# Two-layer graph convolution plus edge-attributed message passing, written as one hand-synchronised five-engine kernel with software-pipelined loops

A Trainium2 kernel in raw Bass, reviewed for correctness before it was run.

## The reference

~~~python
import numpy as np
import jax
import jax.numpy as jnp
def _softmax(x, axis=-1):
    return jax.nn.softmax(x, axis=axis)
def _gelu(x):
    return jax.nn.gelu(x, approximate=True)
def _silu(x):
    return jax.nn.silu(x)
def _sigmoid(x):
    return jax.nn.sigmoid(x)
def _layernorm(x, axis=-1, eps=1e-05):
    m = jnp.mean(x, axis=axis, keepdims=True)
    v = jnp.var(x, axis=axis, keepdims=True)
    return (x - m) / jnp.sqrt(v + eps)
def _scatter_add(tgt, idx, src, axis=0):
    return tgt.at[idx].add(src)
def _segment_sum(src, seg, n):
    return jax.ops.segment_sum(src, seg, n)
kernel_name = 'mk_gnn_preln_d2_gnn_r64_f84491'
def setup_inputs(seed: int=0):
    np.random.seed(seed)
    _w = jnp.asarray
    def _rec_inputs():
        import jax
        import jax.numpy as jnp
        _gk = jax.random.key(seed)
        x = -0.0001006 + 1 * jax.random.normal(jax.random.fold_in(_gk, 1), (100000, 96), jnp.float32)
        src = jax.random.randint(jax.random.fold_in(_gk, 2), (50000,), 0, 100000, jnp.int32)
        dst = jnp.minimum((100000 * jax.random.uniform(jax.random.fold_in(_gk, 3), (50000,)) ** 2.0).astype(jnp.int32), 99999)
        _o = jnp.argsort(dst, stable=True)
        src = src[_o]
        dst = dst[_o]
        edge_attr_96 = 5.93493e-05 + 1.00006 * jax.random.normal(jax.random.fold_in(_gk, 11), (50000, 96), jnp.float32)
        return (x, src, dst, edge_attr_96)
    x, src, dst, edge_attr_96 = _rec_inputs()
    def _L0_gnn_setup():
        import jax, jax.numpy as jnp
        import numpy as np
        N_NODES = 50000
        N_EDGES = 12500
        D = 96
        LN_EPS = 1e-05
        def _layer(h, src, dst, norm, n_nodes, W, b, g, be):
            h = h @ W
            msg = h[src] * norm[:, None]
            h = jax.ops.segment_sum(msg, dst, num_segments=n_nodes) + b
            h = jnp.tanh(h)
            mu = jnp.mean(h, axis=-1, keepdims=True)
            var = jnp.mean(jnp.square(h - mu), axis=-1, keepdims=True)
            h = (h - mu) * jax.lax.rsqrt(var + LN_EPS)
            return h * g + be
        key = jax.random.key(seed)
        ks = jax.random.split(key, 4)
        x = jax.random.normal(ks[0], (N_NODES, D), dtype=jnp.float32)
        edge_index = jax.random.randint(ks[1], (2, N_EDGES), 0, N_NODES, dtype=jnp.int64)
        scale = 1.0 / np.sqrt(D)
        W0 = jax.random.normal(ks[2], (D, D), dtype=jnp.float32) * scale
        W1 = jax.random.normal(ks[3], (D, D), dtype=jnp.float32) * scale
        b0 = jnp.zeros((D,), jnp.float32)
        b1 = jnp.zeros((D,), jnp.float32)
        g0 = jnp.ones((D,), jnp.float32)
        g1 = jnp.ones((D,), jnp.float32)
        be0 = jnp.zeros((D,), jnp.float32)
        be1 = jnp.zeros((D,), jnp.float32)
        return {'x': x, 'edge_index': edge_index, 'W0': W0, 'b0': b0, 'g0': g0, 'be0': be0, 'W1': W1, 'b1': b1, 'g1': g1, 'be1': be1}
    _L0_gnn_all = _L0_gnn_setup()
    _L0_gnn_in = {k: v for k, v in _L0_gnn_all.items() if k in ('W0', 'b0', 'g0', 'be0', 'W1', 'b1', 'g1', 'be1')}
    del _L0_gnn_all
    def _L1_gnn_setup():
        import jax, jax.numpy as jnp
        import numpy as np
        N_NODES = 50000
        N_EDGES = 12500
        DIM = 96
        key = jax.random.key(seed)
        k = jax.random.split(key, 6)
        x = jax.random.normal(k[0], (N_NODES, DIM), dtype=jnp.float32)
        edge_index = jax.random.randint(k[1], (2, N_EDGES), 0, N_NODES, dtype=jnp.int64)
        edge_attr = jax.random.normal(k[2], (N_EDGES, DIM), dtype=jnp.float32)
        scale = 1.0 / np.sqrt(DIM)
        W1 = jax.random.normal(k[3], (DIM, DIM), dtype=jnp.float32) * scale
        b1 = jnp.zeros((DIM,), dtype=jnp.float32)
        W2 = jax.random.normal(k[4], (DIM, DIM), dtype=jnp.float32) * scale
        b2 = jnp.zeros((DIM,), dtype=jnp.float32)
        return {'x': x, 'edge_index': edge_index, 'edge_attr': edge_attr, 'W1': W1, 'b1': b1, 'W2': W2, 'b2': b2}
    _L1_gnn_all = _L1_gnn_setup()
    _L1_gnn_in = {k: v for k, v in _L1_gnn_all.items() if k in ('W1', 'b1', 'W2', 'b2')}
    del _L1_gnn_all
    return {'x': x, 'src': src, 'dst': dst, 'edge_attr_96': edge_attr_96, 'L0_gnn_W0': _L0_gnn_in['W0'], 'L0_gnn_b0': _L0_gnn_in['b0'], 'L0_gnn_g0': _L0_gnn_in['g0'], 'L0_gnn_be0': _L0_gnn_in['be0'], 'L0_gnn_W1': _L0_gnn_in['W1'], 'L0_gnn_b1': _L0_gnn_in['b1'], 'L0_gnn_g1': _L0_gnn_in['g1'], 'L0_gnn_be1': _L0_gnn_in['be1'], 'L1_gnn_W1': _L1_gnn_in['W1'], 'L1_gnn_b1': _L1_gnn_in['b1'], 'L1_gnn_W2': _L1_gnn_in['W2'], 'L1_gnn_b2': _L1_gnn_in['b2']}
def reference(x, src, dst, edge_attr_96, L0_gnn_W0, L0_gnn_b0, L0_gnn_g0, L0_gnn_be0, L0_gnn_W1, L0_gnn_b1, L0_gnn_g1, L0_gnn_be1, L1_gnn_W1, L1_gnn_b1, L1_gnn_W2, L1_gnn_b2):
    import jax
    import jax.numpy as jnp
    def _L0_gnn_ref(x, edge_index, W0, b0, g0, be0, W1, b1, g1, be1):
        import jax, jax.numpy as jnp
        import numpy as np
        N_NODES = 50000
        N_EDGES = 12500
        D = 96
        LN_EPS = 1e-05
        def _layer(h, src, dst, norm, n_nodes, W, b, g, be):
            h = h @ W
            msg = h[src] * norm[:, None]
            h = jax.ops.segment_sum(msg, dst, num_segments=n_nodes) + b
            h = jnp.tanh(h)
            mu = jnp.mean(h, axis=-1, keepdims=True)
            var = jnp.mean(jnp.square(h - mu), axis=-1, keepdims=True)
            h = (h - mu) * jax.lax.rsqrt(var + LN_EPS)
            return h * g + be
        n = x.shape[0]
        loops = jnp.arange(n, dtype=edge_index.dtype)
        src = jnp.concatenate([edge_index[0], loops])
        dst = jnp.concatenate([edge_index[1], loops])
        deg = jax.ops.segment_sum(jnp.ones(src.shape, x.dtype), dst, num_segments=n)
        dis = jax.lax.rsqrt(deg)
        norm = dis[src] * dis[dst]
        h = _layer(x, src, dst, norm, n, W0, b0, g0, be0)
        h = _layer(h, src, dst, norm, n, W1, b1, g1, be1)
        return h
    def _L1_gnn_ref(x, edge_index, edge_attr, W1, b1, W2, b2):
        import jax, jax.numpy as jnp
        import numpy as np
        N_NODES = 50000
        N_EDGES = 12500
        DIM = 96
        src = edge_index[0]
        dst = edge_index[1]
        msg = jax.nn.relu(x[src] + edge_attr)
        aggr = jax.ops.segment_sum(msg, dst, num_segments=x.shape[0])
        h = x + aggr
        h = jax.nn.relu(h @ W1 + b1) @ W2 + b2
        return x + jax.nn.relu(h)
    edge_index = jnp.stack([src, dst])
    h = jnp.maximum(_layernorm(x, axis=-1), 0.0)
    x = x + _L0_gnn_ref(h, edge_index, L0_gnn_W0, L0_gnn_b0, L0_gnn_g0, L0_gnn_be0, L0_gnn_W1, L0_gnn_b1, L0_gnn_g1, L0_gnn_be1)
    h = jnp.maximum(_layernorm(x, axis=-1), 0.0)
    x = x + _L1_gnn_ref(h, edge_index, edge_attr_96, L1_gnn_W1, L1_gnn_b1, L1_gnn_W2, L1_gnn_b2)
    return x
_drawn_inputs = setup_inputs
def setup_inputs(seed=0):
    import zlib
    import numpy as np
    out = dict(_drawn_inputs(seed))
    spreads = {'L0_gnn_b0': (0.0, 0.1),
     'L0_gnn_g0': (1.0, 0.2),
     'L0_gnn_be0': (0.0, 0.1),
     'L0_gnn_b1': (0.0, 0.1),
     'L0_gnn_g1': (1.0, 0.2),
     'L0_gnn_be1': (0.0, 0.1),
     'L1_gnn_b1': (0.0, 0.388),
     'L1_gnn_b2': (0.0, 0.1)}
    factors = {}
    for name, (base, spread) in spreads.items():
        noise = np.random.default_rng([zlib.crc32(name.encode()), seed]).standard_normal(out[name].shape)
        drawn = base * np.exp(spread * noise) if base else spread * noise
        out[name] = jnp.asarray(drawn.astype(out[name].dtype))
    for name, factor in factors.items():
        out[name] = (out[name] * factor).astype(out[name].dtype)
    return out
~~~

## The kernel

A first version; none has passed the check yet.

The kernel counts in-degrees with one-hot matmuls. It then keeps a pre-scaled feature `table` and a self-loop-seeded `accum` in DRAM and runs three gather, combine and scatter-add passes over 50000 edges. Edges go in groups of 500: an equality matrix sums messages that share a destination, the first such edge adds the sum into `accum`, and the others add into spare rows. Between passes, dense phases do scale, transpose, projection, tanh, layer norm and residual on 1024-row blocks. A helper, `steps`, gives each engine a prologue, a register loop and an epilogue, with per-slot semaphores.

~~~python
from contextlib import ExitStack
import concourse.bass as bass
from concourse import mybir
def gnn_kernel(nc, x, src, dst, edge_attr, w0, b0, g0, be0, w1, b1, g1, be1, mw1, mb1, mw2, mb2, out):
    fp32, fp16, bf16, i32 = mybir.dt.float32, mybir.dt.float16, mybir.dt.bfloat16, mybir.dt.int32
    ALU = mybir.AluOpType
    ACT = mybir.ActivationFunctionType
    ds = bass.ds
    N, D = x.shape
    E = src.shape[0]
    P, S = 128, 8
    BLOCK = P * S
    BLOCKS = -(-N // BLOCK)
    PADDED = BLOCKS * BLOCK
    TAIL_P = (N - (BLOCKS - 1) * BLOCK) // S
    EP, U = 125, 4
    PER_P = E // EP
    GROUP = EP * U
    GROUPS = PER_P // U
    SPARE = PADDED
    COLS = BLOCKS * S
    HALF = COLS // 2
    EPS = 1e-5
    assert EP * PER_P == E and GROUPS * U == PER_P and TAIL_P * S == N - (BLOCKS - 1) * BLOCK
    assert BLOCKS % 2 == 0 and GROUPS % 2 == 0 and HALF <= 512
    table = nc.dram_tensor("table", (PADDED, D), fp32, kind="Internal").ap()
    accum = nc.dram_tensor("accum", (PADDED + GROUP, D), fp32, kind="Internal").ap()
    skip = nc.dram_tensor("skip", (PADDED, D), fp32, kind="Internal").ap()
    dst_rows = nc.dram_tensor("dst_rows", (GROUPS, GROUP), fp32, kind="Internal").ap()
    def rows(t, blk, parts=P):
        return t[ds(blk * BLOCK, parts * S), :].rearrange("(p s) d -> p (s d)", s=S)
    def steps(eng, count, unroll, base, stages, peel=0):
        lags = [lag for lag, _ in stages]
        lo, hi = min(lags), max(lags)
        first = max(-(-hi // unroll), peel)
        last = (count - 1 + lo) // unroll
        def run(turn, at, k0):
            for j in range(unroll):
                for lag, stage in stages:
                    slot, q = (j - lag) % unroll, (j - lag) // unroll
                    if k0 is None:
                        n = at + q if q else at
                        stage(n, slot, n * unroll + (slot - base * unroll))
                    elif 0 <= k0 + j - lag < count:
                        stage(turn + base + q, slot, k0 + j - lag)
        for turn in range(lo // unroll, first):
            run(turn, None, turn * unroll)
        with eng.Fori(base + first, base + last) as at:
            run(None, at, None)
        for turn in range(last, -(-(count + hi) // unroll)):
            run(turn, None, turn * unroll)
    ctx = ExitStack()
    with ctx:
        def sb(name, shape, dt=fp32):
            return ctx.enter_context(nc.sbuf_tensor(name, shape, dt))
        def sbs(name, n, shape, dt=fp32):
            return [sb(f"{name}{i}", shape, dt) for i in range(n)]
        def sem(name):
            return ctx.enter_context(nc.semaphore(name))
        def sems(name, n=2):
            return [sem(f"{name}{i}") for i in range(n)]
        ident = sb("ident", [P, P])
        neg_half = sb("neg_half", [P, 1])
        w0a, w1a, mw2a = (sb(n, [D + 1, D]) for n in ("w0a", "w1a", "mw2a"))
        mw1s = sb("mw1s", [D, D])
        mb1s = sb("mb1s", [D, 1])
        gains = [sb("gain0", [P, D]), sb("gain1", [P, D])]
        shifts = [sb("shift0", [P, D]), sb("shift1", [P, D])]
        dis = sb("dis", [P, COLS])
        deg = sb("deg", [P, COLS])
        src_i = sb("src_i", [EP, PER_P], i32)
        dst_i = sb("dst_i", [EP, PER_P], i32)
        dst_f = sb("dst_f", [EP, PER_P])
        dst_sp = sb("dst_sp", [EP, PER_P])
        row_i = sb("row_i", [EP, PER_P], i32)
        part_i = sb("part_i", [EP, PER_P], i32)
        high_i = sb("high_i", [EP, PER_P], i32)
        low_i = sb("low_i", [EP, PER_P], i32)
        part_f = sb("part_f", [EP, PER_P])
        col_f = sb("col_f", [EP, PER_P])
        count_up = sb("count_up", [EP, COLS], fp16)
        hot = sbs("hot", 2, [EP, U, P + COLS], bf16)
        spare_f = sb("spare_f", [EP, U])
        place = sb("place", [EP, GROUP])
        before = sb("before", [EP, U, GROUP])
        zeros = sb("zeros", [EP, U * D])
        src_slot = sbs("src_slot", 2, [EP, U], i32)
        row_slot = sbs("row_slot", 2, [EP, U], i32)
        dst_row = sbs("dst_row", 2, [P, GROUP])
        same = sbs("same", 2, [EP, U, GROUP])
        junk = sb("junk", [EP, U, GROUP], bf16)
        earlier = sbs("earlier", 2, [EP, U])
        chosen = sbs("chosen", 2, [EP, U])
        got = sbs("got", 2, [EP, U, D])
        attr = sbs("attr", 2, [EP, U, D])
        message = sbs("message", 2, [EP, U, D])
        summed = sbs("summed", 2, [EP, U, D])
        x_in = sbs("x_in", 4, [P, S, D])
        a_in = sbs("a_in", 2, [P, S, D])
        scaled = sbs("scaled", 2, [P, S, D])
        turned = sbs("turned", 2, [D + 1, BLOCK])
        hidden = sbs("hidden", 2, [D + 1, BLOCK])
        tanhs = sbs("tanhs", 2, [P, S, D])
        normed = sbs("normed", 2, [P, S, D])
        gained = sbs("gained", 2, [P, S, D])
        shifted = sbs("shifted", 2, [P, S, D])
        x1 = sbs("x1", 2, [P, S, D])
        h_out = sbs("h_out", 4, [P, S, D])
        x_plus_h = sbs("x_plus_h", 2, [P, S, D])
        stats = sbs("stats", 4, [P, S, 6])
        mean2, mdiff, m2sum, mdiff2, var, rstd, ln_a, ln_b = (
            sbs(n, 4, [P, S]) for n in ("mean2", "mdiff", "m2sum", "mdiff2", "var", "rstd", "ln_a", "ln_b"))
        dis_slot = sbs("dis_slot", 2, [P, S])
        stats2 = sbs("stats2_", 2, [P, S, 6])
        mean2b, mdiffb, m2sumb, mdiff2b, varb, rstdb, ln_a2, ln_b2 = (
            sbs(n, 2, [P, S]) for n in ("mean2b", "mdiffb", "m2sumb", "mdiff2b", "varb", "rstdb", "ln_a2", "ln_b2"))
        ps = [ctx.enter_context(nc.psum_tensor(f"ps{i}", [P, 2, 512], fp32)) for i in range(4)]
        HS = S // 2 * D
        edges_in = sem("edges_in")
        weights_in = sem("weights_in")
        spare_zeroed = sem("spare_zeroed")
        consts_ready = sem("consts_ready")
        fill = sem("fill")
        ones_ready = sem("ones_ready")
        index_ready = sem("index_ready")
        index_step = sem("index_step")
        dst_rows_out = sem("dst_rows_out")
        hot_ready = sems("hot_ready")
        hot_used = sems("hot_used")
        deg_counted = sem("deg_counted")
        deg_ready = sem("deg_ready")
        dis_ready = sem("dis_ready")
        p0_x = sems("p0_x", 4)
        p0_step = sems("p0_step", 4)
        p0_var = sems("p0_var", 4)
        p0_rstd = sems("p0_rstd", 4)
        p0_ab = sems("p0_ab", 4)
        p0_applied = sems("p0_applied", 4)
        p0_stored = sems("p0_stored", 4)
        c_in, c_scaled, c_turned, c_evicted, c_mm, c_tanh = (
            sems(n) for n in ("c_in", "c_scaled", "c_turned", "c_evicted", "c_mm", "c_tanh"))
        c_step, c_var, c_rstd, c_ab, c_applied, c_gained, c_out, c_stored = (
            sems(n) for n in ("c_step", "c_var", "c_rstd", "c_ab", "c_applied", "c_gained", "c_out", "c_stored"))
        d_x, d_shifted, d_x1, d_step, d_var, d_rstd, d_ab, d_skip, d_skip_stored = (
            sems(n) for n in ("d_x", "d_shifted", "d_x1", "d_step", "d_var", "d_rstd", "d_ab", "d_skip", "d_skip_stored"))
        m_in, m_skip, m_turned, m_evicted, m_mm1, m_hidden, m_mm2, m_out, m_stored = (
            sems(n) for n in ("m_in", "m_skip", "m_turned", "m_evicted", "m_mm1", "m_hidden", "m_mm2", "m_out", "m_stored"))
        e_begun = sem("e_begun")
        e_row, e_same, e_rows, e_step, e_src, e_got, e_mm, e_summed, e_added, e_attr, e_msg = (
            sems(n) for n in ("e_row", "e_same", "e_rows", "e_step", "e_src", "e_got", "e_mm", "e_summed",
                              "e_added", "e_attr", "e_msg"))
        BT = BLOCKS // 2
        GT = GROUPS // 2
        P0_USES = [len(range(j, BLOCKS, 4)) for j in range(4)]
        def scatters_done(eng, r):
            for j in range(2):
                eng.wait_ge(e_added[j], 16 * U * GT * (r + 1))
        block = ctx.enter_context(nc.Block())
        @block.sync
        def _(sp):
            sp.dma_start(dst_i[:, :], dst.rearrange("(p c) -> p c", p=EP)).then_inc(edges_in, 16)
            sp.dma_start(src_i[:, :], src.rearrange("(p c) -> p c", p=EP)).then_inc(edges_in, 16)
            for tile, w, b in ((w0a, w0, b0), (w1a, w1, b1), (mw2a, mw2, mb2)):
                sp.dma_start(tile[0:D, :], w).then_inc(weights_in, 16)
                sp.dma_start(tile[D:D + 1, :], b.rearrange("(a d) -> a d", a=1)).then_inc(weights_in, 16)
            sp.dma_start(mw1s[:, :], mw1).then_inc(weights_in, 16)
            sp.dma_start(mb1s[:, :], mb1.rearrange("(d a) -> d a", a=1)).then_inc(weights_in, 16)
            for tile, v in ((gains[0], g0), (gains[1], g1), (shifts[0], be0), (shifts[1], be1)):
                sp.dma_start(tile[:, :], v.rearrange("(a d) -> a d", a=1).to_broadcast([P, D])).then_inc(weights_in, 16)
            sp.wait_ge(consts_ready, 1)
            sp.dma_start(accum[SPARE:SPARE + GROUP, :].rearrange("(p u) d -> p (u d)", u=U),
                         zeros[:, :]).then_inc(spare_zeroed, 16)
            sp.wait_ge(index_step, 1)
            sp.dma_start(dst_rows.rearrange("g (p u) -> p g u", u=U),
                         dst_f[:, :].rearrange("p (g u) -> p g u", u=U)).then_inc(dst_rows_out, 16)
            def load_x0(n, j, blk):
                sp.wait_ge(p0_applied[j], n)
                parts = TAIL_P if isinstance(blk, int) and blk == BLOCKS - 1 else P
                sp.dma_start(x_in[j][0:parts, :, :].rearrange("p s d -> p (s d)"),
                             rows(x, blk, parts)).then_inc(p0_x[j], 16)
            steps(sp, BLOCKS, 4, 0, [(0, load_x0)])
            sp.wait_ge(dst_rows_out, 16)
            for r in range(3):
                def load_row(n, j, g):
                    sp.wait_ge(e_same[j], n)
                    if r == 0:
                        sp.wait_ge(e_rows[j], n)
                    sp.dma_start(dst_row[j][:, :], dst_rows[ds(g, 1), :].to_broadcast([P, GROUP])
                                 ).then_inc(e_row[j], 16)
                def load_attr(n, j, g):
                    sp.wait_ge(e_msg[j], n - 2 * GT)
                    sp.dma_start(attr[j][:, :, :].rearrange("p u d -> p (u d)"),
                                 edge_attr.rearrange("(p c) d -> p (c d)", p=EP)[:, ds(g * (U * D), U * D)]
                                 ).then_inc(e_attr[j], 16)
                steps(sp, GROUPS, 2, r * GT, [(0, load_row)] + ([(0, load_attr)] if r == 2 else []))
                scatters_done(sp, r)
                if r < 2:
                    def load_accum(n, j, blk):
                        sp.wait_ge(c_scaled[j], n)
                        sp.dma_start(a_in[j][:, :, :].rearrange("p s d -> p (s d)"),
                                     rows(accum, blk)).then_inc(c_in[j], 16)
                    def load_x(n, j, blk):
                        sp.wait_ge(d_shifted[j], n - BT)
                        parts = TAIL_P if isinstance(blk, int) and blk == BLOCKS - 1 else P
                        sp.dma_start(x_in[j][0:parts, :, :].rearrange("p s d -> p (s d)"),
                                     rows(x, blk, parts)).then_inc(d_x[j], 16)
                    steps(sp, BLOCKS, 2, r * BT, [(0, load_accum)] + ([(2, load_x)] if r == 1 else []))
                else:
                    for j in range(2):
                        sp.wait_ge(d_skip_stored[j], 16 * BT)
                    def load_last(n, j, blk):
                        sp.wait_ge(m_turned[j], n)
                        sp.dma_start(a_in[j][:, :, :].rearrange("p s d -> p (s d)"),
                                     rows(accum, blk)).then_inc(m_in[j], 16)
                        sp.wait_ge(m_out[j], n)
                        sp.dma_start(x_in[j][:, :, :].rearrange("p s d -> p (s d)"),
                                     rows(skip, blk)).then_inc(m_skip[j], 16)
                    steps(sp, BLOCKS, 2, 0, [(0, load_last)])
        @block.gpsimd
        def _(pool):
            pool.memset(zeros[:, :], 0.0)
            pool.memset(neg_half[:, :], -0.5)
            pool.memset(ident[:, :], 0.0).then_inc(fill, 1)
            pool.iota(count_up[:, :], [[1, COLS]], base=0, channel_multiplier=0, allow_small_or_imprecise_dtypes=True)
            pool.iota(place[:, :], [[1, GROUP]], base=0, channel_multiplier=-U, allow_small_or_imprecise_dtypes=True)
            pool.iota(spare_f[:, :], [[EP, U]], base=SPARE, channel_multiplier=1, allow_small_or_imprecise_dtypes=True)
            pool.wait_ge(fill, 1)
            pool.affine_select(out=ident[:, :], in_=ident[:, :], compare_op=ALU.not_equal, fill=1.0,
                               base=0, pattern=[[-1, P]], channel_multiplier=1).then_inc(consts_ready, 1)
            pool.wait_ge(deg_ready, 1)
            pool.tensor_tensor(dis[:, :], deg[:, :], neg_half[:, :].to_broadcast([P, COLS]), ALU.pow
                               ).then_inc(dis_ready, 1)
            def power(var_ready, var_t, rstd_t, rstd_ready):
                def stage(n, j, blk):
                    pool.wait_ge(var_ready[j], n + 1)
                    pool.tensor_tensor(rstd_t[j][:, :], var_t[j][:, :], neg_half[:, :].to_broadcast([P, S]),
                                       ALU.pow).then_inc(rstd_ready[j], 1)
                return stage
            steps(pool, BLOCKS, 4, 0, [(0, power(p0_var, var, rstd, p0_rstd))])
            for r in range(3):
                if r == 0:
                    pool.wait_ge(spare_zeroed, 16)
                    for j in range(4):
                        pool.wait_ge(p0_stored[j], 32 * P0_USES[j])
                else:
                    for j in range(2):
                        pool.wait_ge(c_stored[j], 32 * BT * r)
                def scatter(n, j, g):
                    pool.wait_ge(e_summed[j], n + 1)
                    pool.wait_ge(e_rows[j], n + 1)
                    pool.wait_ge(e_added[1 - j], 16 * U * (n + j))
                    pool.sem_inc(e_begun, 1)
                    for u in range(U):
                        pool.indirect_dma_start(
                            out=accum[:, :], out_offset=bass.IndirectOffsetOnAxis(ap=row_slot[j][:, u:u + 1], axis=0),
                            in_=summed[j][:, u, :], in_offset=None, compute_op=ALU.add).then_inc(e_added[j], 16)
                def gather(n, j, g):
                    pool.wait_ge(e_src[j], n + 1)
                    pool.sem_inc(e_begun, 1)
                    for u in range(U):
                        pool.indirect_dma_start(
                            out=got[j][:, u, :], out_offset=None, in_=table[:, :],
                            in_offset=bass.IndirectOffsetOnAxis(ap=src_slot[j][:, u:u + 1], axis=0)
                        ).then_inc(e_got[j], 16)
                steps(pool, GROUPS, 2, r * GT, [(0, scatter), (-2, gather)])
                if r == 2:
                    continue
                last_pass = r == 1
                def gain(n, j, blk):
                    pool.wait_ge(c_applied[j], n + 1)
                    pool.wait_ge(c_out[j], n)
                    pool.tensor_tensor(gained[j][:, :, :], normed[j][:, :, :],
                                       gains[r][:, :].unsqueeze(1).to_broadcast([P, S, D]), ALU.mult
                                       ).then_inc(c_gained[j], 1)
                def shift_x(n, j, blk):
                    pool.wait_ge(d_x[j], 16 * (n + 1 - BT))
                    pool.wait_ge(c_out[j], n)
                    pool.tensor_tensor(shifted[j][:, :, :], x_in[j][:, :, :],
                                       shifts[1][:, :].unsqueeze(1).to_broadcast([P, S, D]), ALU.add
                                       ).then_inc(d_shifted[j], 1)
                def add_skip(n, j, blk):
                    pool.wait_ge(d_x1[j], n + 1 - BT)
                    pool.wait_ge(d_skip_stored[j], 16 * (n - BT))
                    pool.tensor_tensor(x_plus_h[j][:, :, :], x1[j][:, :, :], h_out[j][:, :, :], ALU.add
                                       ).then_inc(d_skip[j], 1)
                def power_d(n, j, blk):
                    pool.wait_ge(d_var[j], n + 1 - BT)
                    pool.tensor_tensor(rstdb[j][:, :], varb[j][:, :], neg_half[:, :].to_broadcast([P, S]),
                                       ALU.pow).then_inc(d_rstd[j], 1)
                if last_pass:
                    stages = [(4, add_skip), (0, power(c_var, var, rstd, c_rstd)), (1, gain), (1, shift_x), (2, power_d)]
                else:
                    stages = [(0, power(c_var, var, rstd, c_rstd)), (1, gain)]
                steps(pool, BLOCKS, 2, r * BT, stages)
        @block.vector
        def _(dve):
            for j in range(2):
                dve.memset(turned[j][D:D + 1, :], 1.0)
                dve.memset(hidden[j][D:D + 1, :], 1.0).then_inc(ones_ready, 1)
            dve.wait_ge(edges_in, 32)
            dve.tensor_copy(dst_f[:, :], dst_i[:, :]).then_inc(index_step, 1)
            dve.tensor_scalar(part_i[:, :], dst_i[:, :], 3, P - 1, ALU.arith_shift_right, ALU.bitwise_and)
            dve.tensor_scalar(high_i[:, :], dst_i[:, :], 10, 3, ALU.arith_shift_right, ALU.logical_shift_left)
            dve.tensor_scalar(low_i[:, :], dst_i[:, :], S - 1, None, ALU.bitwise_and).then_inc(index_step, 1)
            dve.wait_ge(index_step, 2)
            dve.tensor_copy(part_f[:, :], part_i[:, :])
            dve.tensor_tensor(col_f[:, :], high_i[:, :], low_i[:, :], ALU.add).then_inc(index_step, 1)
            dve.wait_ge(consts_ready, 1)
            dve.tensor_tensor(dst_sp[:, :].rearrange("p (g u) -> p g u", u=U),
                              dst_f[:, :].rearrange("p (g u) -> p g u", u=U),
                              spare_f[:, :].unsqueeze(1).to_broadcast([EP, GROUPS, U]), ALU.subtract)
            for u in range(U):
                dve.tensor_scalar(before[:, u, :], place[:, :], float(u), None, ALU.is_lt).then_inc(index_ready, 1)
            dve.wait_ge(index_step, 3)
            def one_hot(n, j, g):
                dve.wait_ge(hot_used[j], n)
                for u in range(U):
                    dve.tensor_scalar(hot[j][:, u, 0:P], count_up[:, 0:P], part_f[:, ds(g * U + u, 1)], None,
                                      ALU.is_equal)
                    last = dve.tensor_scalar(hot[j][:, u, P:P + COLS], count_up[:, :], col_f[:, ds(g * U + u, 1)],
                                             None, ALU.is_equal)
                last.then_inc(hot_ready[j], 1)
            steps(dve, GROUPS, 2, 0, [(0, one_hot)])
            dve.wait_ge(deg_counted, 1)
            dve.tensor_scalar(deg[:, :].rearrange("p (h c) -> p h c", h=2), ps[0][:, :, 0:HALF], 1.0, None,
                              ALU.add).then_inc(deg_ready, 1)
            def variance(st, m2, md, ms, md2, va, step, waits, src_t, var_ready):
                def stage(n, j, blk, k=0):
                    s = step[j]
                    for i in range(S):
                        last = dve.bn_stats(st[j][:, i, :], src_t[j][:, i, :])
                    last.then_inc(s, 1)
                    dve.wait_ge(s, 3 * (n - k) + 1)
                    dve.tensor_tensor(m2[j][:, :], st[j][:, :, 1], st[j][:, :, 4], ALU.add)
                    dve.scalar_tensor_tensor(out=ms[j][:, :], in0=st[j][:, :, 2], scalar=EPS * D,
                                             in1=st[j][:, :, 5], op0=ALU.add, op1=ALU.add)
                    dve.tensor_tensor(md[j][:, :], st[j][:, :, 1], st[j][:, :, 4], ALU.subtract).then_inc(s, 1)
                    dve.wait_ge(s, 3 * (n - k) + 2)
                    dve.scalar_tensor_tensor(out=md2[j][:, :], in0=md[j][:, :], scalar=0.25, in1=md[j][:, :],
                                             op0=ALU.mult, op1=ALU.mult).then_inc(s, 1)
                    dve.wait_ge(s, 3 * (n - k) + 3)
                    dve.scalar_tensor_tensor(out=va[j][:, :], in0=ms[j][:, :], scalar=1.0 / D, in1=md2[j][:, :],
                                             op0=ALU.mult, op1=ALU.add).then_inc(var_ready[j], 1)
                return stage
            var0 = variance(stats, mean2, mdiff, m2sum, mdiff2, var, p0_step, None, x_in, p0_var)
            def stats0(n, j, blk):
                dve.wait_ge(p0_x[j], 16 * (n + 1))
                var0(n, j, blk)
            def scales0(n, j, blk):
                dve.wait_ge(p0_rstd[j], n + 1)
                dve.wait_ge(p0_applied[j], n)
                dve.tensor_tensor(ln_a[j][:, :], rstd[j][:, :], dis[:, ds(blk * S, S)], ALU.mult
                                  ).then_inc(p0_ab[j], 1)
                dve.wait_ge(p0_ab[j], 2 * n + 1)
                dve.scalar_tensor_tensor(out=ln_b[j][:, :], in0=mean2[j][:, :], scalar=-0.5, in1=ln_a[j][:, :],
                                         op0=ALU.mult, op1=ALU.mult).then_inc(p0_ab[j], 1)
            dve.wait_ge(dis_ready, 1)
            steps(dve, BLOCKS, 4, 0, [(0, stats0), (1, scales0)])
            dve.wait_ge(index_ready, U)
            for r in range(3):
                def compare(n, j, g):
                    dve.wait_ge(e_row[j], 16 * (n + 1))
                    dve.wait_ge(e_mm[j], n)
                    for u in range(U):
                        last = dve.tensor_scalar(same[j][:, u, :], dst_row[j][0:EP, :], dst_f[:, ds(g * U + u, 1)],
                                                 None, ALU.is_equal)
                    last.then_inc(e_same[j], 1)
                def choose(n, j, g):
                    for u in range(U):
                        last = dve.scalar_tensor_tensor(
                            out=junk[:, u, :], in0=dst_row[j][0:EP, :], scalar=dst_f[:, ds(g * U + u, 1)],
                            in1=before[:, u, :], op0=ALU.is_equal, op1=ALU.mult, accum_out=earlier[j][:, u:u + 1])
                    last.then_inc(e_step[j], 1)
                    dve.wait_ge(e_step[j], 3 * n + 1)
                    dve.scalar_tensor_tensor(out=chosen[j][:, :], in0=earlier[j][:, :], scalar=0.0,
                                             in1=dst_sp[:, ds(g * U, U)], op0=ALU.is_equal, op1=ALU.mult
                                             ).then_inc(e_step[j], 1)
                    dve.wait_ge(e_step[j], 3 * n + 2)
                    dve.tensor_tensor(row_i[:, ds(g * U, U)], chosen[j][:, :], spare_f[:, :], ALU.add
                                      ).then_inc(e_step[j], 1)
                    dve.wait_ge(e_step[j], 3 * n + 3)
                def take_rows(n, j, g):
                    dve.wait_ge(e_added[j], 16 * U * n)
                    dve.tensor_scalar(row_slot[j][:, :], row_i[:, ds(g * U, U)], 0.0, None, ALU.add).then_inc(e_rows[j], 1)
                def add_attr(n, j, g):
                    dve.wait_ge(e_got[j], 16 * U * (n + 1))
                    dve.wait_ge(e_attr[j], 16 * (n + 1 - 2 * GT))
                    dve.tensor_tensor(message[j][:, :, :], got[j][:, :, :], attr[j][:, :, :], ALU.add
                                      ).then_inc(e_step[j], 1)
                    dve.wait_ge(e_step[j], n + 1 + GT)
                    dve.tensor_scalar(message[j][:, :, :], message[j][:, :, :], 0.0, None, ALU.max
                                      ).then_inc(e_msg[j], 1)
                stages = [(0, compare)]
                if r == 0:
                    stages.append((0, choose))
                stages.append((0, take_rows))
                if r == 2:
                    stages.append((0, add_attr))
                steps(dve, GROUPS, 2, r * GT, stages)
                if r == 2:
                    continue
                last_pass = r == 1
                def scale(n, j, blk):
                    dve.wait_ge(c_in[j], 16 * (n + 1))
                    dve.wait_ge(c_turned[j], n)
                    dve.tensor_tensor(scaled[j][:, :, :], a_in[j][:, :, :],
                                      dis[:, ds(blk * S, S)].unsqueeze(2).to_broadcast([P, S, D]), ALU.mult
                                      ).then_inc(c_scaled[j], 1)
                var1 = variance(stats, mean2, mdiff, m2sum, mdiff2, var, c_step, None, tanhs, c_var)
                def stats1(n, j, blk):
                    dve.wait_ge(c_tanh[j], n + 1)
                    var1(n, j, blk)
                def scales1(n, j, blk):
                    dve.wait_ge(c_rstd[j], n + 1)
                    dve.wait_ge(c_applied[j], n)
                    if last_pass:
                        dve.tensor_copy(ln_a[j][:, :], rstd[j][:, :]).then_inc(c_ab[j], 1)
                    else:
                        dve.wait_ge(c_out[j], n)
                        dve.tensor_scalar(dis_slot[j][:, :], dis[:, ds(blk * S, S)], 1.0, None, ALU.mult)
                        dve.tensor_tensor(ln_a[j][:, :], rstd[j][:, :], dis[:, ds(blk * S, S)], ALU.mult
                                          ).then_inc(c_ab[j], 1)
                    dve.wait_ge(c_ab[j], 2 * n + 1)
                    dve.scalar_tensor_tensor(out=ln_b[j][:, :], in0=mean2[j][:, :], scalar=-0.5, in1=ln_a[j][:, :],
                                             op0=ALU.mult, op1=ALU.mult).then_inc(c_ab[j], 1)
                def add_shift(n, j, blk):
                    dve.wait_ge(c_gained[j], n + 1)
                    dve.wait_ge(c_stored[j], 32 * n)
                    for i in range(S):
                        last = dve.scalar_tensor_tensor(out=h_out[j][:, i, :], in0=shifts[0][:, :],
                                                        scalar=dis_slot[j][:, i:i + 1], in1=gained[j][:, i, :],
                                                        op0=ALU.mult, op1=ALU.add)
                    last.then_inc(c_out[j], 1)
                var2 = variance(stats2, mean2b, mdiffb, m2sumb, mdiff2b, varb, d_step, None, x1, d_var)
                def residual(n, j, blk):
                    dve.wait_ge(c_gained[j], n + 1)
                    dve.wait_ge(d_shifted[j], n + 1 - BT)
                    dve.wait_ge(d_skip[j], n - BT)
                    dve.tensor_tensor(x1[j][:, :, :], gained[j][:, :, :], shifted[j][:, :, :], ALU.add
                                      ).then_inc(c_out[j], 1)
                    dve.wait_ge(c_out[j], n + 1)
                    var2(n, j, blk, k=BT)
                def scales2(n, j, blk):
                    dve.wait_ge(d_rstd[j], n + 1 - BT)
                    dve.wait_ge(d_x1[j], n - BT)
                    dve.tensor_copy(ln_a2[j][:, :], rstdb[j][:, :])
                    dve.scalar_tensor_tensor(out=ln_b2[j][:, :], in0=mean2b[j][:, :], scalar=-0.5,
                                             in1=rstdb[j][:, :], op0=ALU.mult, op1=ALU.mult).then_inc(d_ab[j], 1)
                if last_pass:
                    stages = [(-2, scale), (1, scales1), (0, stats1), (3, scales2), (2, residual)]
                else:
                    stages = [(-2, scale), (1, scales1), (0, stats1), (2, add_shift)]
                steps(dve, BLOCKS, 2, r * BT, stages)
            def finish(n, j, blk):
                dve.wait_ge(m_mm2[j], n + 1)
                dve.wait_ge(m_skip[j], 16 * (n + 1))
                dve.wait_ge(m_stored[j], 16 * n)
                dve.scalar_tensor_tensor(out=h_out[j][:, :, :].rearrange("p (h s) d -> p h (s d)", h=2),
                                         in0=ps[2 + j][:, :, 0:HS], scalar=0.0,
                                         in1=x_in[j][:, :, :].rearrange("p (h s) d -> p h (s d)", h=2),
                                         op0=ALU.max, op1=ALU.add).then_inc(m_out[j], 1)
            steps(dve, BLOCKS, 2, 0, [(0, finish)])
        @block.scalar
        def _(act):
            def apply0(n, j, blk):
                act.wait_ge(p0_ab[j], 2 * n + 2)
                act.wait_ge(p0_stored[j], 32 * n)
                for i in range(S):
                    last = act.activation(h_out[j][:, i, :], x_in[j][:, i, :], ACT.Relu,
                                          bias=ln_b[j][:, i:i + 1], scale=ln_a[j][:, i:i + 1])
                last.then_inc(p0_applied[j], 1)
            def store0(n, j, blk):
                act.wait_ge(p0_applied[j], n + 1)
                for t in (table, accum):
                    act.dma_start(rows(t, blk), h_out[j][:, :, :].rearrange("p s d -> p (s d)")
                                  ).then_inc(p0_stored[j], 16)
            steps(act, BLOCKS, 4, 0, [(2, store0), (1, apply0)])
            for r in range(3):
                def take_src(n, j, g):
                    act.wait_ge(e_mm[j], n)
                    act.copy(src_slot[j][:, :], src_i[:, ds(g * U, U)]).then_inc(e_src[j], 1)
                def evict_sums(n, j, g):
                    act.wait_ge(e_mm[j], n + 1)
                    act.wait_ge(e_added[j], 16 * U * n)
                    act.copy(summed[j][:, :, :].rearrange("p u d -> p (u d)"), ps[j][0:EP, 0, 0:U * D]
                             ).then_inc(e_summed[j], 1)
                steps(act, GROUPS, 2, r * GT, [(-2, take_src), (0, evict_sums)])
                if r == 2:
                    continue
                last_pass = r == 1
                def evict(n, j, blk):
                    act.wait_ge(c_turned[j], n + 1)
                    act.wait_ge(c_mm[j], n)
                    act.copy(turned[j][0:D, :].rearrange("p (h c) -> p h c", h=2), ps[j][0:D, :, :]
                             ).then_inc(c_evicted[j], 1)
                def tanh(n, j, blk):
                    act.wait_ge(c_mm[j], n + 1)
                    act.wait_ge(c_applied[j], n)
                    act.activation(tanhs[j][:, :, :].rearrange("p (h s) d -> p h (s d)", h=2),
                                   ps[2 + j][:, :, 0:HS], ACT.Tanh).then_inc(c_tanh[j], 1)
                def apply(n, j, blk):
                    act.wait_ge(c_ab[j], 2 * n + 2)
                    act.wait_ge(c_gained[j], n)
                    for i in range(S):
                        last = act.activation(normed[j][:, i, :], tanhs[j][:, i, :], ACT.Identity,
                                              bias=ln_b[j][:, i:i + 1], scale=ln_a[j][:, i:i + 1])
                    last.then_inc(c_applied[j], 1)
                def apply2(n, j, blk):
                    act.wait_ge(d_ab[j], n + 1 - BT)
                    act.wait_ge(c_stored[j], 32 * n)
                    act.wait_ge(d_skip[j], n - BT)
                    for i in range(S):
                        last = act.activation(h_out[j][:, i, :], x1[j][:, i, :], ACT.Relu,
                                              bias=ln_b2[j][:, i:i + 1], scale=ln_a2[j][:, i:i + 1])
                    last.then_inc(d_x1[j], 1)
                def store(n, j, blk):
                    if last_pass:
                        act.wait_ge(d_x1[j], n + 1 - BT)
                    else:
                        act.wait_ge(c_out[j], n + 1)
                    for t in (table, accum):
                        act.dma_start(rows(t, blk), h_out[j][:, :, :].rearrange("p s d -> p (s d)")
                                      ).then_inc(c_stored[j], 16)
                def store_skip(n, j, blk):
                    act.wait_ge(d_skip[j], n + 1 - BT)
                    act.dma_start(rows(skip, blk), x_plus_h[j][:, :, :].rearrange("p s d -> p (s d)")
                                  ).then_inc(d_skip_stored[j], 16)
                if last_pass:
                    stages = [(4, store), (5, store_skip), (-1, evict), (0, tanh), (1, apply), (3, apply2)]
                else:
                    stages = [(3, store), (-1, evict), (0, tanh), (1, apply)]
                steps(act, BLOCKS, 2, r * BT, stages)
            def evict_last(n, j, blk):
                act.wait_ge(m_turned[j], n + 1)
                act.wait_ge(m_mm1[j], n)
                act.copy(turned[j][0:D, :].rearrange("p (h c) -> p h c", h=2), ps[0][0:D, :, :]
                         ).then_inc(m_evicted[j], 1)
            def hide(n, j, blk):
                act.wait_ge(m_mm1[j], n + 1)
                act.wait_ge(m_mm2[j], n)
                act.activation(hidden[j][0:D, :].rearrange("p (h c) -> p h c", h=2), ps[1][0:D, :, :],
                               ACT.Relu, bias=mb1s[:, :]).then_inc(m_hidden[j], 1)
            def store_out(n, j, blk):
                act.wait_ge(m_out[j], n + 1)
                parts = TAIL_P if isinstance(blk, int) and blk == BLOCKS - 1 else P
                act.dma_start(rows(out, blk, parts), h_out[j][0:parts, :, :].rearrange("p s d -> p (s d)")
                              ).then_inc(m_stored[j], 16)
            steps(act, BLOCKS, 2, 0, [(2, store_out), (0, hide), (-1, evict_last)])
            for j in range(2):
                act.wait_ge(m_stored[j], 16 * BT)
        @block.tensor
        def _(pe):
            def count(n, j, g):
                pe.wait_ge(hot_ready[j], n + 1)
                for u in range(U):
                    for h in range(2):
                        last = pe.matmul(ps[0][:, h, 0:HALF], hot[j][:, u, 0:P],
                                         hot[j][:, u, P + h * HALF:P + (h + 1) * HALF],
                                         start=isinstance(g, int) and g == 0 and u == 0,
                                         stop=isinstance(g, int) and g == GROUPS - 1 and u == U - 1)
                last.then_inc(hot_used[j], 1)
                if isinstance(g, int) and g == GROUPS - 1:
                    pe.wait_ge(hot_used[j], n + 1)
                    pe.sem_inc(deg_counted, 1)
            steps(pe, GROUPS, 2, 0, [(0, count)], peel=1)
            pe.wait_ge(weights_in, 16 * 12)
            pe.wait_ge(ones_ready, 2)
            pe.wait_ge(consts_ready, 1)
            for r in range(3):
                def sums(n, j, g):
                    pe.wait_ge(e_same[j], n + 1)
                    if r == 2:
                        pe.wait_ge(e_msg[j], n + 1 - 2 * GT)
                        rhs = message
                    else:
                        pe.wait_ge(e_got[j], 16 * U * (n + 1))
                        rhs = got
                    pe.wait_ge(e_summed[j], n)
                    for i in range(U):
                        for u in range(U):
                            last = pe.matmul(ps[j][0:EP, 0, i * D:(i + 1) * D],
                                             same[j][:, u, :].rearrange("p (q i) -> p i q", i=U)[:, i, :],
                                             rhs[j][:, u, :], start=u == 0, stop=u == U - 1)
                    last.then_inc(e_mm[j], 1)
                steps(pe, GROUPS, 2, r * GT, [(0, sums)])
                if r == 2:
                    continue
                wa = (w0a, w1a)[r]
                def turn(n, j, blk):
                    pe.wait_ge(c_scaled[j], n + 1)
                    pe.wait_ge(c_evicted[j], n)
                    for i in range(S):
                        last = pe.transpose(ps[j][0:D, i // 4, (i % 4) * P:(i % 4 + 1) * P],
                                            scaled[j][:, i, :], ident[:, :])
                    last.then_inc(c_turned[j], 1)
                def project(n, j, blk):
                    pe.wait_ge(c_evicted[j], n + 1)
                    pe.wait_ge(c_tanh[j], n)
                    for i in range(S):
                        last = pe.matmul(ps[2 + j][:, i // 4, (i % 4) * D:(i % 4 + 1) * D],
                                         turned[j][:, i * P:(i + 1) * P], wa[:, :], start=True, stop=True)
                    last.then_inc(c_mm[j], 1)
                steps(pe, BLOCKS, 2, r * BT, [(-1, turn), (0, project)])
            def hide_mm(n, j, blk):
                pe.wait_ge(m_evicted[j], n + 1)
                pe.wait_ge(m_hidden[1 - j], n + j)
                for h in range(2):
                    last = pe.matmul(ps[1][0:D, h, :], mw1s[:, :], turned[j][0:D, h * 512:(h + 1) * 512],
                                     start=True, stop=True)
                last.then_inc(m_mm1[j], 1)
            def turn_last(n, j, blk):
                pe.wait_ge(m_in[j], 16 * (n + 1))
                pe.wait_ge(m_evicted[1 - j], n + j)
                for i in range(S):
                    last = pe.transpose(ps[0][0:D, i // 4, (i % 4) * P:(i % 4 + 1) * P],
                                        a_in[j][:, i, :], ident[:, :])
                last.then_inc(m_turned[j], 1)
            def project_last(n, j, blk):
                pe.wait_ge(m_hidden[j], n + 1)
                pe.wait_ge(m_out[j], n)
                for i in range(S):
                    last = pe.matmul(ps[2 + j][:, i // 4, (i % 4) * D:(i % 4 + 1) * D],
                                     hidden[j][:, i * P:(i + 1) * P], mw2a[:, :], start=True, stop=True)
                last.then_inc(m_mm2[j], 1)
            steps(pe, BLOCKS, 2, 0, [(0, hide_mm), (-1, turn_last), (0, project_last)])
_INS = ['x', 'src', 'dst', 'edge_attr_96', 'L0_gnn_W0', 'L0_gnn_b0', 'L0_gnn_g0', 'L0_gnn_be0', 'L0_gnn_W1',
        'L0_gnn_b1', 'L0_gnn_g1', 'L0_gnn_be1', 'L1_gnn_W1', 'L1_gnn_b1', 'L1_gnn_W2', 'L1_gnn_b2']
def kernel(**inputs):
    import numpy as np
    import concourse.bacc as bacc
    from concourse.bass_utils import run_bass_kernel_spmd
    nc = bacc.Bacc("TRN2", target_bir_lowering=False, num_devices=1)
    arrays, args = {}, []
    for name in _INS:
        a = np.ascontiguousarray(inputs[name])
        arrays[f"in_{name}"] = a
        args.append(nc.dram_tensor(f"in_{name}", a.shape, mybir.dt.from_np(a.dtype), kind="ExternalInput").ap())
    x = inputs["x"]
    args.append(nc.dram_tensor("out_0", x.shape, mybir.dt.float32, kind="ExternalOutput").ap())
    gnn_kernel(nc, *args)
    return run_bass_kernel_spmd(nc, [arrays], core_ids=[0]).results[0]["out_0"]
~~~

## The check

The check is the build for the chip, then a run in the instruction-level simulator with its race detector on. The run must end, and the outputs must be finite and agree with the reference within bounds. The ways it can end:

A. it passes
B. a data race: two accesses to the same memory (SBUF, PSUM or DRAM) that nothing orders, a PSUM bank conflict among them
C. a semaphore race: a wait that different increments can meet, or an increment or clear that is not ordered with a wait and can change what the wait sees
D. deadlock or hang: instructions wait on each other for ever, whether the build finds the cycle, the simulator stops, or the run times out
E. NaN or inf turns up in an output or on the way
F. wrong values: finite, but they differ from the reference by more than the check allows
G. a read of memory that was never written or still holds another tile's data, or an access out of bounds
H. the build refuses the kernel: no space, an operand or instruction that the hardware rules do not allow, or a check of the builder such as low-precision accumulation
I. the chip stops the program with an error

## The review, before the run

**Sizes.** BLOCKS=98, BT=49, GROUPS=100, GT=50, TAIL_P=84, COLS=784, HALF=392. SBUF sums to about 179 KiB per partition. The four `ps` tensors fill exactly the eight PSUM banks. There are 131 semaphores.

**`steps`.** `last=(count-1+lo)//unroll` keeps the final item out of the register loop, so the integer tail tests fire. With unroll 4 and count 98, turn 24 handles 96 and 97, and `P0_USES` is 25, 25, 24, 24. Pass 1 on ScalarE (lags -1 to 5) ends at turn 51 with `store_skip(97)`. `peel=1` makes g=0 static, so `start` fires once per bank.

**Scatter-add, the riskiest part.** Four indirect accumulates are in flight per group.
- Row uniqueness: `earlier==0` keeps one edge per destination. The rest get SPARE+p+125u, which is distinct over 500 rows and zeroed beforehand.
- Group order: `pool.wait_ge(e_added[1 - j], 16 * U * (n + j))` equals everything issued on the other slot, so groups are serial.
- Reuse: `row_slot` and `summed` wait `e_added[j]` at 64n. `scatters_done` waits 3200(r+1).
- Every wait covers the full total of increments outstanding, so no partial sum of DMA increments can satisfy it.

**Gather.** `got` is reused only after `e_src`, and both that and the rewrite of `src_slot` follow `e_mm[j] >= n`. In pass 2, `e_mm` follows `e_msg`, so the VectorE read of `got` is covered. `table` is complete by 32·BT·r on `c_stored`.

**`e_step`.** There are three increments per group in pass 0, 150 per slot. Pass 2 waits n+1+50 with n from 100, so 151 first. Correct.

**Dense passes, step k.**
- Pass 1, VectorE: scale(k+2), scales1(k-1), stats1(k), scales2(k-3), residual(k-2).
- `residual(k-2)` needs `add_skip(k-4)` at GpSimd step k, which needs `apply2(k-4)` at ScalarE step k-1.
- `apply2(k-3)` needs `scales2(k-3)`, behind `tanh(k)`, which ScalarE has already issued.
- `shift_x(k-1)` needs `load_x(k-1)`, whose SP queue is held by `c_scaled(k-1)` and `d_shifted(k-3)`.
- No cycle was found in pass 0, pass 1 or the final MLP.

**Buffer reuse.** `x1` waits `d_skip`. `h_out` waits `c_stored` and `d_skip`. `ln_a` waits `c_applied`. `tanhs` waits `c_applied`, which follows `stats1`. `c_stored` and `p0_stored` take 32 per block and are waited at 32n. Same-engine reads after writes on VectorE and ScalarE are fenced (`c_out >= n+1`, `p0_ab >= 2n+1`, `p0_applied >= n+1`).

**PSUM.** Edge sums alternate `ps[0]` and `ps[1]` behind `e_summed`. The MLP serialises `ps[0]` with `m_evicted[1-j] >= n+j` and `ps[1]` with `m_hidden[1-j] >= n+j`. In `sums`, the four column groups of one bank run one after another. By the Trainium skill's "PSUM — Partial Sum Buffer", a new start clears bits and not data, so finished columns survive. `deg` is read before reuse, through VectorE order into `e_same`.

**Uninitialised data.** Partitions 84–127 of the tail hold an earlier block's x, which is finite. Padded rows have degree 1. Row 96 of `turned` and `hidden` is set to one and fenced by `ones_ready`. `weights_in` gets exactly 12 DMAs.

**Numerics.** Pre-scaling by `dis` and aggregating before the projection is linear and exact in form. Variance is (M2e+M2o+eps·D)/D + 0.25·(difference of means)², right for 48+48 elements. Row numbers stay below 2^24. The second residual, x1 + h + relu(MLP), matches the reference.

**Doubts left.**
- Register-offset pointer scalars such as `dst_f[:, ds(g * U + u, 1)]`.
- `pow` on GpSimd.
- `accum_out` with `op1=mult` must mean a sum; a product would break the duplicate choice.
- A detector that treats an indirect write as the whole of `accum` would flag the four concurrent scatters.

Least trust: `choose` and the four scatter-adds that depend on it.

A 57%, B 10%, C 4%, D 5%, E 1%, F 8%, G 2%, H 12%, I 1%.

Forecast: A.

## The result

The version passed the check.

## Why

The run passed, and no run with a part left out is shown. The reasons below therefore come from the code, and every broken variant named here is not run.

**Scatter-add.** Two things must hold: rows are distinct inside a group, and groups do not overlap.
- `choose` counts earlier edges with the same destination. Only a zero count keeps the real row. The rest get `spare_f`, which is SPARE + p + 125u, giving 500 distinct rows.
- `pool.wait_ge(e_added[1 - j], 16 * U * (n + j))` waits for all that the other slot has issued: n groups for j=0 and n+1 for j=1. The slot's own earlier group was already awaited one group before.
- With plain `n`, group g-1 could still be adding when an odd g starts. The edges are sorted, and `EP, U = 125, 4` cuts each partition's 400 edges into fours. Destination 0 expects about 158 edges, all on partition 0, so neighbouring groups do hit the same row and an addition could be lost.

**Counts that cannot be met early.** `e_got[j]` must reach 64(n+1). The next gather on that slot waits `e_src`, and `take_src` waits `act.wait_ge(e_mm[j], n)`. No later gather can add to the count before the reader has passed. `e_row`, `e_attr`, `c_in`, `d_x` and `m_skip` follow the same pattern.

**`e_step` across passes.** Pass 0 leaves 150 per slot. Pass 2 starts at n=100 and waits `n + 1 + GT`, which is 151. Without `GT` the wait for 101 would already be met, and the in-place maximum could read `message` before the add had landed.

**`steps`.** `last = (count - 1 + lo) // unroll` puts the last block in the static epilogue, so `blk == BLOCKS - 1` is seen as an integer. Inside the loop, block 97 would read x rows up to 100352 of 100000. `peel=1` does the same for `start` at g=0.

**Pass 1, the tightest pipeline.** `residual(k-2)` waits for `add_skip(k-4)`, which GpSimd runs first in step k. That needs `apply2(k-4)` from ScalarE step k-1, which needs `scales2(k-4)` from VectorE step k-1, which needs `power_d(k-4)` from GpSimd step k-2. Each need in this chain points to an earlier step or an earlier place in the same step, so this chain closes no cycle.

**PSUM.** In `sums`, each 96-column group finishes its four matmuls before the next `start`, so clearing the bank's bits loses no partial sum. With the i and u loops swapped, a later `start` would clear bits under open sums. `e_summed`, `c_evicted`, `c_tanh`, and in the MLP `m_evicted[1 - j]`, `m_hidden[1 - j]` and `m_out[j]`, hand the banks back within each phase.

**Indirect ordering.** ScalarE never waits on `edges_in` before reading `src_i`. It is covered because `apply0`, earlier in ScalarE's program, waits on VectorE results made after `dve.wait_ge(edges_in, 32)`. `gains`, `shifts` and `mb1s` are covered in the same way through the TensorE wait on `weights_in`.

**Algebra.** `dis` is positive, so folding it into the layer norm's scale and bias before Relu changes nothing. `skip` holds x1 + h, and `accum` holds h plus the aggregate.

**Not settled.** The evidence does not show how the detector models an indirect write, how much margin the values had, or which waits are redundant. `e_begun` is incremented but never waited on, and nothing shows whether it matters.

## On a chip

The Trainium skill's "DMA: Bandwidth & Descriptors" says that an accumulating DMA reads its destination and writes it later with nothing holding the bytes in between, so on a chip the four concurrent scatters need the distinct rows. The same page says that transfers under 512 B do a read-modify-write; these rows are 384 B, and nothing shown says whether concurrent updates of neighbouring rows are safe.

## The review in hindsight

The forecast was right. The step that decided it was working the scatter in numbers: `16 * U * (n + j)` was matched against what the other slot had issued, and 500 distinct spare rows were counted. The phase change of `e_step` (150, then 151) and the step-by-step trace of pass 1 closed the next two risks.

Its listed doubts were about meaning more than ordering. The pass answers most of them for the simulator: register-offset pointer scalars and `pow` on GpSimd were accepted, and the four concurrent scatters were not flagged.

For the `accum_out` doubt, what a product would do could be worked out from the values, and the pass then speaks against it. A product over 500 mostly zero entries would be zero, so every duplicate would keep its real row. Four edges of one partition often share destination 0, so several of the four concurrent scatters would add to one row.

One real gap is that the review never says what orders the load of `src_i` before ScalarE reads it, or `gains` before GpSimd does. Neither engine waits on the loading semaphore. The order exists only through other engines' waits, and such a place deserves a line of its own.

## What to carry to other kernels

When accumulating DMAs share a table, check two things separately: distinct rows within what is in flight together, and a wait for the full count of everything issued before. Where a semaphore lives across phases, compute its value at each phase's first trip, because a stale surplus makes a wait pass at once. For each DMA semaphore, check that the next transfer counted on it cannot be issued before the reader has passed its wait or the transfers that the wait counts have landed, or that the wait's count includes that transfer in full. Where an engine reads a loaded buffer without waiting on its load, write down the chain of other waits that covers it.
